# Setup phase of a quantised two-path convolution: host-side weight layout, weight sums on TensorE, and the order of the setup work

A Trainium2 kernel in raw Bass, reviewed for correctness before it was run.

## The reference

~~~python
import numpy as np
import jax
import jax.numpy as jnp
def _softmax(x, axis=-1):
    return jax.nn.softmax(x, axis=axis)
def _gelu(x):
    return jax.nn.gelu(x, approximate=True)
def _silu(x):
    return jax.nn.silu(x)
def _sigmoid(x):
    return jax.nn.sigmoid(x)
def _layernorm(x, axis=-1, eps=1e-5):
    m = jnp.mean(x, axis=axis, keepdims=True)
    v = jnp.var(x, axis=axis, keepdims=True)
    return (x - m) / jnp.sqrt(v + eps)
def _scatter_add(tgt, idx, src, axis=0):
    return tgt.at[idx].add(src)
def _segment_sum(src, seg, n):
    return jax.ops.segment_sum(src, seg, n)
kernel_name = 'mk_conv_seq_d1_conv_nchw128_1a1f66'
def setup_inputs(seed: int = 0):
    np.random.seed(seed)
    _w = jnp.asarray
    def _rec_inputs():
        import jax
        import jax.numpy as jnp
        _gk = jax.random.key(seed)
        x = -0.0003957 + 1 * jax.random.normal(jax.random.fold_in(_gk, 1), (32, 128, 56, 56), jnp.float32)
        return x
    x = _rec_inputs()
    def _L0_conv_setup():
        import jax, jax.numpy as jnp
        import numpy as np
        POOL_K = 8
        THRESH = 0.05
        EPS = 1e-05
        def _round_ste(x):
            return x + jax.lax.stop_gradient(jnp.round(x) - x)
        def _quant_act_uint(x, scale, bits):
            n = 2.0 ** bits - 1.0
            return jnp.clip(_round_ste(x / scale), 0.0, n) * scale
        def _quant_weight_per_oc(w, bits):
            n = 2.0 ** (bits - 1) - 1.0
            s = jnp.max(jnp.abs(w), axis=(1, 2, 3), keepdims=True) / n
            return jnp.clip(_round_ste(w / s), -n, n) * s
        def _conv(x, w):
            return jax.lax.conv_general_dilated(x, w, window_strides=(1, 1), padding=((1, 1), (1, 1)), dimension_numbers=('NCHW', 'OIHW', 'NCHW'))
        def _predictor_mask(x):
            B, C, H, W = x.shape
            pooled = x.reshape(B, C, H // POOL_K, POOL_K, W // POOL_K, POOL_K).mean(axis=(3, 5))
            m = pooled >= THRESH
            m = jnp.repeat(jnp.repeat(m, POOL_K, axis=2), POOL_K, axis=3)
            return jax.lax.stop_gradient(m)
        key = jax.random.key(seed)
        k1, k2, k3 = jax.random.split(key, 3)
        x = jax.random.normal(k1, (32, 128, 56, 56), jnp.float32)
        w_high = jax.random.normal(k2, (128, 128, 3, 3), jnp.float32) * 0.05
        w_low = jax.random.normal(k3, (128, 128, 3, 3), jnp.float32) * 0.05
        return {'x': x, 'w_high': w_high, 'w_low': w_low, 'act_scale_high': jnp.float32(0.02), 'act_scale_low': jnp.float32(0.04)}
    _L0_conv_all = _L0_conv_setup()
    _L0_conv_in = {k: v for k, v in _L0_conv_all.items() if k in ('w_high', 'w_low', 'act_scale_high', 'act_scale_low', )}
    del _L0_conv_all
    return {
        "x": x,
        "L0_conv_w_high": _L0_conv_in["w_high"],
        "L0_conv_w_low": _L0_conv_in["w_low"],
        "L0_conv_act_scale_high": _L0_conv_in["act_scale_high"],
        "L0_conv_act_scale_low": _L0_conv_in["act_scale_low"],
    }
def reference(x, L0_conv_w_high, L0_conv_w_low, L0_conv_act_scale_high, L0_conv_act_scale_low):
    import jax
    import jax.numpy as jnp
    def _L0_conv_ref(x, w_high, w_low, act_scale_high, act_scale_low):
        import jax, jax.numpy as jnp
        import numpy as np
        POOL_K = 8
        THRESH = 0.05
        EPS = 1e-05
        def _round_ste(x):
            return x + jax.lax.stop_gradient(jnp.round(x) - x)
        def _quant_act_uint(x, scale, bits):
            n = 2.0 ** bits - 1.0
            return jnp.clip(_round_ste(x / scale), 0.0, n) * scale
        def _quant_weight_per_oc(w, bits):
            n = 2.0 ** (bits - 1) - 1.0
            s = jnp.max(jnp.abs(w), axis=(1, 2, 3), keepdims=True) / n
            return jnp.clip(_round_ste(w / s), -n, n) * s
        def _conv(x, w):
            return jax.lax.conv_general_dilated(x, w, window_strides=(1, 1), padding=((1, 1), (1, 1)), dimension_numbers=('NCHW', 'OIHW', 'NCHW'))
        def _predictor_mask(x):
            B, C, H, W = x.shape
            pooled = x.reshape(B, C, H // POOL_K, POOL_K, W // POOL_K, POOL_K).mean(axis=(3, 5))
            m = pooled >= THRESH
            m = jnp.repeat(jnp.repeat(m, POOL_K, axis=2), POOL_K, axis=3)
            return jax.lax.stop_gradient(m)
        mask = _predictor_mask(x)
        x_high = jnp.where(mask, x, EPS)
        x_low = jnp.where(mask, EPS, x)
        y_high = _conv(_quant_act_uint(x_high, act_scale_high, 8), _quant_weight_per_oc(w_high, 8))
        y_low = _conv(_quant_act_uint(x_low, act_scale_low, 4), _quant_weight_per_oc(w_low, 4))
        return y_high + y_low
    def _gn(v, G=32, eps=1e-5):
        B_, C_, H_, W_ = v.shape
        g = v.reshape(B_, G, C_ // G, H_, W_)
        m = jnp.mean(g, axis=(2, 3, 4), keepdims=True)
        s = jnp.var(g, axis=(2, 3, 4), keepdims=True)
        return ((g - m) / jnp.sqrt(s + eps)).reshape(v.shape)
    def _ln_c(v, eps=1e-6):
        m = jnp.mean(v, axis=1, keepdims=True)
        s = jnp.var(v, axis=1, keepdims=True)
        return (v - m) / jnp.sqrt(s + eps)
    def _ln_t(v, eps=1e-5):
        m = jnp.mean(v, axis=-1, keepdims=True)
        s = jnp.var(v, axis=-1, keepdims=True)
        return (v - m) / jnp.sqrt(s + eps)
    def _to_tokens(v):
        B_, C_, H_, W_ = v.shape
        return v.reshape(B_, C_, H_ * W_).transpose(0, 2, 1)
    def _from_tokens(t, like):
        B_, C_, H_, W_ = like.shape
        return t.transpose(0, 2, 1).reshape(B_, C_, H_, W_)
    x = _L0_conv_ref(x, L0_conv_w_high, L0_conv_w_low, L0_conv_act_scale_high, L0_conv_act_scale_low)
    return x
_drawn_inputs = setup_inputs
def setup_inputs(seed=0):
    import zlib
    import numpy as np
    out = dict(_drawn_inputs(seed))
    spreads = {}
    factors = {}
    for name, (base, spread) in spreads.items():
        noise = np.random.default_rng([zlib.crc32(name.encode()), seed]).standard_normal(out[name].shape)
        drawn = base * np.exp(spread * noise) if base else spread * noise
        out[name] = jnp.asarray(drawn.astype(out[name].dtype))
    for name, factor in factors.items():
        out[name] = (out[name] * factor).astype(out[name].dtype)
    return out
~~~

## The kernel before

This version passed the check below.

~~~python
from contextlib import ExitStack
import concourse.bass as bass
from concourse import mybir
ALU = mybir.AluOpType
ACT = mybir.ActivationFunctionType
AX = mybir.AxisListType
F32 = mybir.dt.float32
F16 = mybir.dt.float16
I16 = mybir.dt.int16
U8 = mybir.dt.uint8
POOL = 8
THRESH = 0.05
EPS = 1e-5
TAPS = 9
BITS = {"h": (8, 8), "l": (4, 4)}
def conv_program(nc, x, w_high, w_low, scale_high, scale_low, y):
    B, C, H, W = x.shape
    OC = w_high.shape[0]
    P = 128
    assert C == P and OC == P and H == 56 and W % POOL == 0 and B % 2 == 0 and B >= 6
    BY, BX = H // POOL, W // POOL
    HW = H * W
    ROWS = POOL
    N = ROWS * W
    assert N <= 512
    PITCH = W + 2
    PLANE = (H + 2) * PITCH + 4
    PAIRS = 4
    BANDS = (("direct", 16), ("winograd", 0), ("direct", 40), ("winograd", 24), ("direct", 48))
    WINO = [row for kind, row in BANDS if kind == "winograd"]
    NW = len(WINO)
    WSTEP = (WINO[1] - WINO[0]) * PITCH
    UNITS = [(row, j) for kind, row in BANDS for j in ((None,) if kind == "direct" else range(4))]
    NU = len(UNITS)
    FIRST_STORE = 24
    FIRST_APPLY = 4
    POOL_PARTS = ((0, 1), (1, 2), (2, 3), (3, BY))
    HALVED = BY - 3
    EXTRA = 2 * 3
    MATS = TAPS + EXTRA
    BORDERS = 2 * 6
    xd = x.rearrange("b c h w -> b c (h w)")
    yd = y.rearrange("b c h w -> b c (h w)")
    with ExitStack() as ctx:
        def sb(name, shape, dt):
            return ctx.enter_context(nc.sbuf_tensor(name, shape, dt))
        def sem(name):
            return ctx.enter_context(nc.semaphore(name))
        psum = ctx.enter_context(nc.psum_tensor("psum", [P, 2 * PAIRS, 512], F32))
        xbuf = [sb(f"xbuf{p}", [P, HW], F32) for p in range(2)]
        ybuf = [sb(f"ybuf{p}", [P, HW], F32) for p in range(2)]
        rounded = {k: sb(f"rounded_{k}", [P, HW], t) for k, t in (("h", U8), ("l", I16))}
        clipped = {k: sb(f"clipped_{k}", [P, HW], F16) for k in "hl"}
        plane = {k: [sb(f"plane_{k}{p}", [P, PLANE], F16) for p in range(2)] for k in "hl"}
        v03 = {k: [sb(f"v03_{k}{p}", [P, NW, (2 * ROWS + 1) * PITCH + 4], F16) for p in range(2)] for k in "hl"}
        v1 = {k: [sb(f"v1_{k}{p}", [P, NW, ROWS * PITCH + 4], F16) for p in range(2)] for k in "hl"}
        v2 = {k: [sb(f"v2_{k}{p}", [P, NW, ROWS * PITCH + 4], F16) for p in range(2)] for k in "hl"}
        half_sum = sb("half_sum", [P, HALVED, POOL // 2 * W], F32)
        pooled = sb("pooled", [P, BY * BX], F32)
        chosen = {k: sb(f"chosen_{k}", [P, BY * BX], F16) for k in "hl"}
        mask = {k: sb(f"mask_{k}", [P, BY, W], F16) for k in "hl"}
        parts = [sb(f"parts{w}", [P, 4, N], F32) for w in range(NW)]
        sums = [sb(f"sums{w}", [P, 2, N], F32) for w in range(NW)]
        PART_AT = (0, 2, 3, 1)
        wraw = {k: sb(f"wraw_{k}", [P, C, TAPS], F32) for k in "hl"}
        wint = {k: sb(f"wint_{k}", [P, C, TAPS], I16) for k in "hl"}
        wq = {k: sb(f"wq_{k}", [P, MATS, C], F16) for k in "hl"}
        half_g = sb("half_g", [P, TAPS, C], F16)
        half_g02 = sb("half_g02", [P, 3, C], F16)
        wT = {k: sb(f"wT_{k}", [P, MATS, OC], F16) for k in "hl"}
        ident = sb("ident", [P, P], F16)
        zero = sb("zero", [P, 1], F16)
        warm = sb("warm", [P, 1], F16)
        act_scale = {k: sb(f"act_scale_{k}", [P, 1], F32) for k in "hl"}
        inv_act = {k: sb(f"inv_act_{k}", [P, 1], F32) for k in "hl"}
        eps_int = {k: sb(f"eps_int_{k}", [P, 1], I16) for k in "hl"}
        q_eps = {k: sb(f"q_eps_{k}", [P, 1], F32) for k in "hl"}
        neg_q_eps = {k: sb(f"neg_q_eps_{k}", [P, 1], F32) for k in "hl"}
        w_max = {k: sb(f"w_max_{k}", [P, 1], F32) for k in "hl"}
        w_scale = {k: sb(f"w_scale_{k}", [P, 1], F32) for k in "hl"}
        w_inv = {k: sb(f"w_inv_{k}", [P, 1], F32) for k in "hl"}
        w_sum = {k: sb(f"w_sum_{k}", [P, 1], F32) for k in "hl"}
        out_scale = {k: sb(f"out_scale_{k}", [P, 1], F32) for k in "hl"}
        neg_out_scale = {k: sb(f"neg_out_scale_{k}", [P, 1], F32) for k in "hl"}
        bias_part = {k: sb(f"bias_part_{k}", [P, 1], F32) for k in "hl"}
        bias = sb("bias", [P, 1], F32)
        s_scales = sem("scales_loaded")
        s_w = {k: sem(f"w_loaded_{k}") for k in "hl"}
        s_ident = sem("ident_ready")
        s_chain = {e: sem(f"setup_chain_{e}") for e in ("vector", "gpsimd")}
        s_w_inv = {k: sem(f"w_inv_ready_{k}") for k in "hl"}
        s_act = sem("act_scales_ready")
        s_border = [sem(f"borders_ready{p}") for p in range(2)]
        s_out_scales = sem("out_scales_ready")
        s_wq = {k: sem(f"wq_ready_{k}") for k in "hl"}
        s_wt = {k: sem(f"w_transposed_{k}") for k in "hl"}
        s_wT = {k: sem(f"wT_ready_{k}") for k in "hl"}
        s_x = [sem(f"x_loaded{p}") for p in range(2)]
        s_half = sem("half_sums_ready")
        s_pooled = sem("x_pooled")
        s_chosen = sem("blocks_chosen")
        s_mask = sem("masks_ready")
        s_round = {k: sem(f"rounded_ready_{k}") for k in "hl"}
        s_clip = {k: sem(f"clipped_ready_{k}") for k in "hl"}
        s_plane = {k: sem(f"plane_ready_{k}") for k in "hl"}
        s_v = {k: sem(f"v_ready_{k}") for k in "hl"}
        s_high = sem("high_product")
        s_low = sem("low_product")
        s_part = sem("high_scaled")
        s_both = sem("both_scaled")
        s_sums = sem("sums_ready")
        s_merged = sem("band_merged")
        s_last_sums = sem("last_sums_ready")
        s_last_merged = sem("last_band_merged")
        s_stored = [sem(f"y_stored{p}") for p in range(2)]
        block = ctx.enter_context(nc.Block())
        def rows(buf, at, count, step=1):
            return buf[:, at:at + count * step * PITCH].rearrange("p (h s w) -> p h s w", s=step, w=PITCH)[:, :, 0, 0:W]
        def moving(k, p, row, j, t):
            if j is None:
                return rows(plane[k][p], (row + t // 3) * PITCH + 1 + t % 3, ROWS)
            w = WINO.index(row)
            if j in (1, 2):
                return rows((v1, v2)[j - 1][k][p][:, w, :], 1 + t, ROWS)
            return rows(v03[k][p][:, w, :], (j // 3) * PITCH + 1 + t, ROWS, 2)
        def stationary(k, j, t):
            if j is None:
                return wT[k][:, t, :]
            return wT[k][:, {0: 0, 1: TAPS, 2: TAPS + 3, 3: 6}[j] + t, :]
        def first_image(n):
            return isinstance(n, int) and n == 0
        def early(n):
            return isinstance(n, int) and n < 2
        def loaded(i):
            return 16 * i + 16
        def over_images(eng, body):
            body(0, 0, 2)
            body(0, 1, 2)
            with eng.Fori(1, B // 2 - 1) as i:
                body(i, 0, 2)
                body(i, 1, 2)
            body(B // 2 - 1, 0, 1)
            body(B // 2 - 1, 1, 0)
        TURN_BANK = {"h": 2 * PAIRS - 4, "l": 2 * PAIRS - 2}
        def setup_link(eng, name):
            count = [0]
            def link(ins):
                count[0] += 1
                ins.then_inc(s_chain[name], 1)
                eng.wait_ge(s_chain[name], count[0])
            return link
        def integer_weights(eng, ops, link, k):
            top = 2.0 ** (BITS[k][1] - 1) - 1.0
            eng.wait_ge(s_w_inv[k], 1)
            link(ops.tensor_scalar(wint[k][:, :, :], wraw[k][:, :, :], w_inv[k][:, 0:1], 1.0, ALU.mult, ALU.mult))
            ops.tensor_scalar(wq[k][:, 0:TAPS, :].rearrange("p t c -> p c t"), wint[k][:, :, :], top, -top,
                              ALU.min, ALU.max).then_inc(s_wq[k], 1)
            eng.wait_ge(s_wq[k], 1)
            if k == "l":
                eng.wait_ge(s_wq["h"], 3)
            link(ops.tensor_scalar(half_g[:, :, :], wq[k][:, 0:TAPS, :], 0.5, 1.0, ALU.mult, ALU.mult))
            link(ops.tensor_tensor(half_g02[:, :, :], half_g[:, 0:3, :], half_g[:, 6:9, :], ALU.add))
            for m, op in enumerate((ALU.add, ALU.subtract)):
                at = TAPS + 3 * m
                ops.tensor_tensor(wq[k][:, at:at + 3, :], half_g02[:, :, :], half_g[:, 3:6, :], op
                                  ).then_inc(s_wq[k], 1)
        def merge(eng, ops, p, w, summed, summed_count, merged):
            for e, op in enumerate((ALU.add, ALU.subtract)):
                ops.tensor_tensor(sums[w][:, e, :], parts[w][:, PART_AT[1], :], parts[w][:, PART_AT[2], :], op
                                  ).then_inc(summed, 1)
            eng.wait_ge(summed, summed_count)
            out = ybuf[p][:, WINO[w] * W:(WINO[w] + 2 * ROWS) * W]
            ops.tensor_tensor(out.rearrange("p (h e w) -> p e h w", e=2, w=W),
                              parts[w][:, 0:2, :].rearrange("p e (h w) -> p e h w", w=W),
                              sums[w][:, :, :].rearrange("p e (h w) -> p e h w", w=W), ALU.add
                              ).then_inc(merged, 1)
        @block.sync
        def _(sp):
            for k, scale in (("h", scale_high), ("l", scale_low)):
                sp.dma_start(act_scale[k][:, :], scale.to_broadcast([P, 1])).then_inc(s_scales, 16)
            for k, w in (("h", w_high), ("l", w_low)):
                sp.dma_start(wraw[k][:, :, :].rearrange("p c t -> p (c t)"),
                             w.rearrange("o c a b -> o (c a b)")).then_inc(s_w[k], 16)
            for p in range(2):
                sp.dma_start(xbuf[p][:, :], xd[p, :, :]).then_inc(s_x[p], 16)
            def load(i, p):
                n = 2 * (i - 1) + p
                sp.wait_ge(s_pooled, held(i, len(POOL_PARTS) * (n + 1)))
                sp.wait_ge(s_round["l"], held(i, 2 * n + 2))
                sp.wait_ge(s_round["h"], held(i, 2 * n + 2))
                sp.dma_start(xbuf[p][:, :], xd[bass.ds(2 * i + p, 1), :, :].rearrange("b c n -> (b c) n")
                             ).then_inc(s_x[p], 16)
            def held(i, value):
                return value if isinstance(i, int) else sp.snap(value)
            def step(i, p, ahead, last=False):
                n = 2 * i + p
                cut = FIRST_STORE * W
                all_units, all_bands = held(i, n * NU + NU), held(i, n * NW + NW)
                sp.wait_ge(s_merged, n * NW + 1)
                sp.dma_start(yd[bass.ds(n, 1), :, 0:cut].rearrange("b c n -> (b c) n"),
                             ybuf[p][:, 0:cut]).then_inc(s_stored[p], 16)
                if ahead:
                    load(i + 1 + p, 1 - p)
                if not last:
                    sp.wait_ge(s_merged, all_bands)
                    sp.wait_ge(s_both, all_units)
                    sp.dma_start(yd[bass.ds(n, 1), :, cut:HW].rearrange("b c n -> (b c) n"),
                                 ybuf[p][:, cut:HW]).then_inc(s_stored[p], 16)
                else:
                    tail = BANDS[-1][1] * W
                    sp.wait_ge(s_last_merged, 1)
                    sp.dma_start(yd[n, :, cut:tail], ybuf[p][:, cut:tail]).then_inc(s_stored[p], 16)
                    sp.wait_ge(s_both, all_units)
                    sp.dma_start(yd[n, :, tail:HW], ybuf[p][:, tail:HW]).then_inc(s_stored[p], 16)
            load(1, 0)
            with sp.Fori(0, B // 2 - 2) as i:
                step(i, 0, True)
                step(i, 1, True)
            step(B // 2 - 2, 0, True)
            step(B // 2 - 2, 1, False)
            step(B // 2 - 1, 0, False)
            step(B // 2 - 1, 1, False, last=True)
            sp.wait_ge(s_stored[0], 32 * (B // 2))
            sp.wait_ge(s_stored[1], 32 * (B // 2) + 16)
        @block.gpsimd
        def _(pool):
            nc.gpsimd.memset(zero[:, :], 0.0).then_inc(s_ident, 1)
            nc.gpsimd.memset(ident[:, :], 0.0).then_inc(s_ident, 1)
            pool.wait_ge(s_ident, 2)
            nc.gpsimd.affine_select(out=ident[:, :], in_=ident[:, :], compare_op=ALU.not_equal, fill=1.0,
                                    base=0, pattern=[[-1, P]], channel_multiplier=1).then_inc(s_ident, 1)
            pool.wait_ge(s_act, 1)
            def borders(p):
                for k in "hl":
                    top = plane[k][p][:, 0:PITCH + 2]
                    sides = plane[k][p][:, 2 * PITCH:(H + 1) * PITCH].rearrange("p (h w) -> p h w", w=PITCH)[:, :, 0:2]
                    bottom = plane[k][p][:, (H + 1) * PITCH:PLANE]
                    for part in (top, sides, bottom):
                        shape = list(part.shape)
                        src = zero[:, :].to_broadcast(shape) if len(shape) == 2 else \
                            zero[:, :].unsqueeze(2).to_broadcast(shape)
                        nc.gpsimd.tensor_scalar(part, src, neg_q_eps[k][:, 0:1], 1.0, ALU.add, ALU.mult
                                                ).then_inc(s_border[p], 1)
                    for buf, at in ((v03, 2 * ROWS * PITCH), (v2, ROWS * PITCH)):
                        nc.gpsimd.memset(buf[k][p][:, :, at:at + 2], 0.0).then_inc(s_border[p], 1)
                    closing = v1[k][p][:, :, ROWS * PITCH:ROWS * PITCH + 2]
                    nc.gpsimd.tensor_scalar(closing, zero[:, :].unsqueeze(2).to_broadcast(list(closing.shape)),
                                            neg_q_eps[k][:, 0:1], 2.0, ALU.add, ALU.mult).then_inc(s_border[p], 1)
            def half_sums(i, p):
                n = 2 * i + p
                pool.wait_ge(s_x[p], loaded(i))
                if not first_image(n):
                    pool.wait_ge(s_pooled, len(POOL_PARTS) * n)
                halves = xbuf[p][:, (BY - HALVED) * POOL * W:HW].rearrange("p (a y w) -> p a y w", a=HALVED, y=2)
                nc.gpsimd.tensor_tensor(half_sum[:, :, :], halves[:, :, 0, :], halves[:, :, 1, :], ALU.add
                                        ).then_inc(s_half, 1)
            def merge_band(n, p, w):
                pool.wait_ge(s_both, n * NU + UNITS.index((WINO[w], 3)) + 1)
                if not first_image(n):
                    pool.wait_ge(s_merged, (n - 1) * NW + w + 1)
                merge(pool, nc.gpsimd, p, w, s_sums, 2 * (n * NW + w + 1), s_merged)
            borders(0)
            integer_weights(pool, nc.gpsimd, setup_link(pool, "gpsimd"), "l")
            half_sums(0, 0)
            borders(1)
            half_sums(0, 1)
            def body(i, p, after):
                n = 2 * i + p
                if not early(n):
                    pool.wait_ge(s_stored[p], 32 * i)
                merge_band(n, p, 0)
                if after == 2:
                    half_sums(i + 1, p)
                if after:
                    merge_band(n, p, 1)
            over_images(pool, body)
        @block.tensor
        def _(pe):
            pe.wait_ge(s_ident, 3)
            def turn_weights(k):
                pe.wait_ge(s_wq[k], 3)
                for t in range(MATS):
                    bank = psum[:, TURN_BANK[k] + t // 8, :].bitcast(F16)
                    last = nc.tensor.transpose(bank[:, (t % 8) * OC:(t % 8 + 1) * OC], wq[k][:, t, :], ident[:, :])
                    if t == 7 or t == MATS - 1:
                        last.then_inc(s_wt[k], 1)
            turn_weights("h")
            turn_weights("l")
            def body(i, p, _):
                n = 2 * i + p
                for u, (row, j) in enumerate(UNITS):
                    pair = u % PAIRS
                    back = PAIRS if u >= PAIRS else NU - max(c for c in range(NU) if c % PAIRS == pair) + u
                    if u >= PAIRS or not first_image(n):
                        pe.wait_ge(s_both, n * NU + u - back + 1)
                    for k, done in (("h", s_high), ("l", s_low)):
                        if u == 0:
                            if first_image(n):
                                pe.wait_ge(s_wT[k], 2)
                            if early(n):
                                pe.wait_ge(s_border[p], BORDERS)
                            pe.wait_ge(s_plane[k], 2 * n + 2)
                        if j == 0 and row == WINO[0]:
                            pe.wait_ge(s_v[k], 3 * n + 3)
                        count = TAPS if j is None else 3
                        for t in range(count):
                            last = nc.tensor.matmul(psum[:, 2 * pair + (k == "l"), 0:N], stationary(k, j, t),
                                                    moving(k, p, row, j, t), start=(t == 0), stop=(t == count - 1))
                        last.then_inc(done, 1)
            over_images(pe, body)
        @block.scalar
        def _(act):
            def cut(part):
                at = FIRST_APPLY * POOL * W
                return slice(0, at) if part == 0 else slice(at, HW)
            def quantise(k, i, p, part):
                n = 2 * i + p
                if part == 0:
                    act.wait_ge(s_x[p], loaded(i))
                    if not first_image(n):
                        act.wait_ge(s_clip[k], 2 * n)
                nc.scalar.activation(rounded[k][:, cut(part)], xbuf[p][:, cut(part)], ACT.Relu,
                                     scale=inv_act[k][:, 0:1]).then_inc(s_round[k], 1)
            def shift_high(n, part):
                act.wait_ge(s_round["h"], 2 * n + part + 1)
                if part == 0 and not first_image(n):
                    act.wait_ge(s_plane["h"], 2 * n)
                nc.scalar.activation(clipped["h"][:, cut(part)], rounded["h"][:, cut(part)], ACT.Identity,
                                     bias=neg_q_eps["h"][:, 0:1]).then_inc(s_clip["h"], 1)
            def masks(n):
                act.wait_ge(s_chosen, 2 * n + 2)
                for k in "hl":
                    if not first_image(n):
                        act.wait_ge(s_plane[k], 2 * n)
                    nc.scalar.copy(mask[k][:, :, :].rearrange("p a (b x) -> p (a b) x", x=POOL),
                                   chosen[k][:, :].unsqueeze(2).to_broadcast([P, BY * BX, POOL])
                                   ).then_inc(s_mask, 1)
            def turned_weights(k):
                for m, (t0, t1) in enumerate(((0, 8), (8, MATS))):
                    act.wait_ge(s_wt[k], m + 1)
                    bank = psum[:, TURN_BANK[k] + m, :].bitcast(F16)
                    nc.scalar.copy(wT[k][:, t0:t1, :], bank[:, 0:(t1 - t0) * OC].rearrange("p (t o) -> p t o", o=OC)
                                   ).then_inc(s_wT[k], 1)
            act.wait_ge(s_ident, 2)
            nc.scalar.activation(warm[:, :], zero[:, :], ACT.Relu)
            act.wait_ge(s_act, 1)
            turned_weights("h")
            for part in range(2):
                quantise("h", 0, 0, part)
            shift_high(0, 0)
            masks(0)
            shift_high(0, 1)
            turned_weights("l")
            for part in range(2):
                quantise("l", 0, 1, part)
            act.wait_ge(s_out_scales, 1)
            def next_image(u, i, p):
                if u == 0:
                    masks(2 * i + p)
                    quantise("h", i, p, 0)
                    quantise("h", i, p, 1)
                if u == 3:
                    shift_high(2 * i + p, 0)
                if u == 5:
                    shift_high(2 * i + p, 1)
            def second_next_image(u, i, p):
                if u == 8:
                    quantise("l", i, p, 0)
                if u == 10:
                    quantise("l", i, p, 1)
            def body(i, p, after):
                n = 2 * i + p
                for u, (row, j) in enumerate(UNITS):
                    if after:
                        next_image(u, i + p, 1 - p)
                    if after == 2:
                        second_next_image(u, i + 1, p)
                    if u == 0 and not early(n):
                        act.wait_ge(s_stored[p], 32 * i)
                    if j == 0 and not first_image(n):
                        act.wait_ge(s_merged, (n - 1) * NW + WINO.index(row) + 1)
                    dst = ybuf[p][:, row * W:row * W + N] if j is None else parts[WINO.index(row)][:, PART_AT[j], :]
                    act.wait_ge(s_high, n * NU + u + 1)
                    nc.scalar.activation(dst, psum[:, 2 * (u % PAIRS), 0:N], ACT.Identity,
                                         bias=0.0 if j in (1, 2) else bias[:, 0:1],
                                         scale=(neg_out_scale if j == 3 else out_scale)["h"][:, 0:1]
                                         ).then_inc(s_part, 1)
            over_images(act, body)
        @block.vector
        def _(dve):
            link = setup_link(dve, "vector")
            dve.wait_ge(s_scales, 32)
            for k in "hl":
                top = 2.0 ** BITS[k][0] - 1.0
                link(nc.vector.reciprocal(inv_act[k][:, :], act_scale[k][:, :]))
                link(nc.vector.tensor_scalar(eps_int[k][:, :], inv_act[k][:, :], EPS, 0.0, ALU.mult, ALU.max))
                link(nc.vector.tensor_scalar(q_eps[k][:, :], eps_int[k][:, :], top, None, ALU.min))
                last = nc.vector.tensor_scalar(neg_q_eps[k][:, :], q_eps[k][:, :], -1.0, None, ALU.mult)
                if k == "h":
                    link(last)
                else:
                    last.then_inc(s_act, 1)
            def weight_scales(k):
                dve.wait_ge(s_w[k], 16)
                link(nc.vector.tensor_reduce(w_max[k][:, :], wraw[k][:, :, :].rearrange("p c t -> p (c t)"), AX.X,
                                             ALU.max, apply_absolute_value=True))
                link(nc.vector.tensor_scalar(w_scale[k][:, :], w_max[k][:, :], 1.0 / (2.0 ** (BITS[k][1] - 1) - 1.0),
                                             None, ALU.mult))
                nc.vector.reciprocal(w_inv[k][:, :], w_scale[k][:, :]).then_inc(s_w_inv[k], 1)
            def output_scales(k):
                dve.wait_ge(s_wq[k], 3)
                link(nc.vector.tensor_reduce(w_sum[k][:, :], wq[k][:, 0:TAPS, :].rearrange("p t c -> p (t c)"), AX.X,
                                             ALU.add))
                link(nc.vector.tensor_tensor(out_scale[k][:, :], w_scale[k][:, :], act_scale[k][:, :], ALU.mult))
                link(nc.vector.tensor_scalar(neg_out_scale[k][:, :], out_scale[k][:, :], -1.0, None, ALU.mult))
                link(nc.vector.tensor_tensor(bias_part[k][:, :], w_sum[k][:, :], q_eps[k][:, :], ALU.mult))
                link(nc.vector.tensor_tensor(bias_part[k][:, :], bias_part[k][:, :], out_scale[k][:, :], ALU.mult))
            def pool_image(i, p, part):
                a0, a1 = POOL_PARTS[part]
                if part == 0:
                    dve.wait_ge(s_x[p], loaded(i))
                if a1 == BY:
                    dve.wait_ge(s_half, 2 * i + p + 1)
                    blocks = half_sum[:, :, :].rearrange("p a (y b x) -> p a b y x", b=BX, x=POOL)
                else:
                    blocks = xbuf[p][:, a0 * POOL * W:a1 * POOL * W].rearrange(
                        "p (a y b x) -> p a b y x", y=POOL, b=BX, x=POOL)
                nc.vector.tensor_reduce(pooled[:, a0 * BX:a1 * BX].rearrange("p (a b) -> p a b", b=BX), blocks,
                                        AX.XY, ALU.add).then_inc(s_pooled, 1)
            def choose(n):
                dve.wait_ge(s_pooled, len(POOL_PARTS) * (n + 1))
                if not first_image(n):
                    dve.wait_ge(s_mask, 2 * n)
                for k, op in (("h", ALU.is_ge), ("l", ALU.is_lt)):
                    nc.vector.tensor_scalar(chosen[k][:, :], pooled[:, :], 1.0 / POOL ** 2, THRESH, ALU.mult, op
                                            ).then_inc(s_chosen, 1)
            def clip_low(n):
                dve.wait_ge(s_round["l"], 2 * n + 2)
                nc.vector.tensor_scalar(clipped["l"][:, :], rounded["l"][:, :], 2.0 ** BITS["l"][0] - 1.0,
                                        q_eps["l"][:, 0:1], ALU.min, ALU.subtract).then_inc(s_clip["l"], 2)
            def apply_mask(k, n, p, part):
                a0, a1 = ((0, FIRST_APPLY), (FIRST_APPLY, BY))[part]
                if part == 0:
                    dve.wait_ge(s_clip[k], 2 * n + 2)
                    dve.wait_ge(s_mask, 2 * n + 2)
                    if not early(n):
                        dve.wait_ge(s_low, (n - 1) * NU)
                inside = rows(plane[k][p], PITCH + 2 + a0 * POOL * PITCH, (a1 - a0) * POOL)
                nc.vector.tensor_tensor(
                    inside.rearrange("p (a y) w -> p a y w", y=POOL),
                    clipped[k][:, a0 * POOL * W:a1 * POOL * W].rearrange("p (a y w) -> p a y w", y=POOL, w=W),
                    mask[k][:, a0:a1, :].unsqueeze(2).to_broadcast([P, a1 - a0, POOL, W]),
                    ALU.mult).then_inc(s_plane[k], 1)
            def transform(k, n, p, which):
                dve.wait_ge(s_plane[k], 2 * n + 2)
                def source(r, count, step):
                    flat = plane[k][p][:, :]
                    at = (WINO[0] + r) * PITCH
                    if step == 1:
                        return bass.AP(flat.tensor, flat.offset + at, [list(flat.ap[0]), [WSTEP, NW], [1, count * PITCH]])
                    return bass.AP(flat.tensor, flat.offset + at,
                                   [list(flat.ap[0]), [WSTEP, NW], [step * PITCH, count], [1, PITCH]])
                if which == 0:
                    nc.vector.tensor_tensor(v03[k][p][:, :, 0:2 * ROWS * PITCH], source(0, 2 * ROWS, 1),
                                            source(2, 2 * ROWS, 1), ALU.subtract).then_inc(s_v[k], 1)
                else:
                    dst, op = ((v1, ALU.add), (v2, ALU.subtract))[which - 1]
                    nc.vector.tensor_tensor(
                        dst[k][p][:, :, 0:ROWS * PITCH].rearrange("p b (h w) -> p b h w", w=PITCH),
                        source(2, ROWS, 2), source(1, ROWS, 2), op).then_inc(s_v[k], 1)
            weight_scales("h")
            integer_weights(dve, nc.vector, link, "h")
            weight_scales("l")
            for part in range(len(POOL_PARTS)):
                pool_image(0, 0, part)
            choose(0)
            nc.vector.tensor_scalar(rounded["l"][:, :], xbuf[0][:, :], inv_act["l"][:, 0:1], 0.0, ALU.mult, ALU.max
                                    ).then_inc(s_round["l"], 2)
            clip_low(0)
            for k in "hl":
                for part in range(2):
                    apply_mask(k, 0, 0, part)
            dve.wait_ge(s_border[0], BORDERS)
            for k in "hl":
                for which in range(3):
                    transform(k, 0, 0, which)
                output_scales(k)
            nc.vector.tensor_tensor(bias[:, :], bias_part["h"][:, :], bias_part["l"][:, :], ALU.add
                                    ).then_inc(s_out_scales, 1)
            for part in range(len(POOL_PARTS)):
                pool_image(0, 1, part)
            choose(1)
            def next_image(u, i, p):
                m = 2 * i + p
                if u == 0:
                    clip_low(m)
                    apply_mask("l", m, p, 0)
                    apply_mask("l", m, p, 1)
                if u in (1, 2):
                    transform("l", m, p, u)
                if u == 5:
                    apply_mask("h", m, p, 0)
                    apply_mask("h", m, p, 1)
                    transform("h", m, p, 0)
                if u in (6, 7):
                    transform("h", m, p, u - 5)
                if u == 10:
                    transform("l", m, p, 0)
            def second_next_image(u, i, p):
                if u in (3, 4):
                    pool_image(i, p, u - 3)
                if u in (8, 9):
                    pool_image(i, p, u - 6)
                if u == 10:
                    choose(2 * i + p)
            def body(i, p, after):
                n = 2 * i + p
                for u, (row, j) in enumerate(UNITS):
                    if after == 2:
                        second_next_image(u, i + 1, p)
                    if after:
                        next_image(u, i + p, 1 - p)
                    dve.wait_ge(s_low, n * NU + u + 1)
                    dve.wait_ge(s_part, n * NU + u + 1)
                    part = ybuf[p][:, row * W:row * W + N] if j is None else parts[WINO.index(row)][:, PART_AT[j], :]
                    nc.vector.scalar_tensor_tensor(part, psum[:, 2 * (u % PAIRS) + 1, 0:N],
                                                   (neg_out_scale if j == 3 else out_scale)["l"][:, 0:1],
                                                   part, ALU.mult, ALU.add).then_inc(s_both, 1)
                    if not after and (row, j) == (WINO[-1], 3):
                        merge_last(n, p)
            def merge_last(n, p):
                w = NW - 1
                dve.wait_ge(s_both, n * NU + UNITS.index((WINO[w], 3)) + 1)
                dve.wait_ge(s_merged, (n - 1) * NW + w + 1)
                merge(dve, nc.vector, p, w, s_last_sums, 2, s_last_merged)
            over_images(dve, body)
def kernel(x, L0_conv_w_high, L0_conv_w_low, L0_conv_act_scale_high, L0_conv_act_scale_low):
    import numpy as np
    import concourse.bacc as bacc
    from concourse.bass_utils import run_bass_kernel_spmd
    nc = bacc.Bacc("TRN2", target_bir_lowering=False, num_devices=1)
    arrays, args = {}, []
    for name, a in (("x", x), ("w_high", L0_conv_w_high), ("w_low", L0_conv_w_low),
                    ("act_scale_high", L0_conv_act_scale_high), ("act_scale_low", L0_conv_act_scale_low)):
        a = np.ascontiguousarray(a)
        if a.ndim < 2:
            a = a.reshape(1, 1)
        arrays[name] = a
        args.append(nc.dram_tensor(name, a.shape, mybir.dt.from_np(a.dtype), kind="ExternalInput").ap())
    b, _, h, w = arrays["x"].shape
    y = nc.dram_tensor("y", (b, arrays["w_high"].shape[0], h, w), F32, kind="ExternalOutput").ap()
    conv_program(nc, *args, y)
    result = run_bass_kernel_spmd(nc, [arrays], core_ids=[0])
    return result.results[0]["y"]
~~~

## The change

The change shortens the setup before the first image. The host now hands the weights over as output channel, tap, input channel, so quantising them reads and writes contiguous runs. The per-channel weight sum for the bias moves from a VectorE reduction to nine small TensorE matmuls of the turned weights against a column of ones, accumulated in an unused column of a PSUM bank. GpSimd takes the first image's half sums earlier, ScalarE makes the masks earlier, and VectorE computes the output scales after both transforms.

~~~diff
--- before.py
+++ after.py
@@ -61,10 +61,10 @@
         mask = {k: sb(f"mask_{k}", [P, BY, W], F16) for k in "hl"}
         parts = [sb(f"parts{w}", [P, 4, N], F32) for w in range(NW)]
         sums = [sb(f"sums{w}", [P, 2, N], F32) for w in range(NW)]
         PART_AT = (0, 2, 3, 1)
-        wraw = {k: sb(f"wraw_{k}", [P, C, TAPS], F32) for k in "hl"}
-        wint = {k: sb(f"wint_{k}", [P, C, TAPS], I16) for k in "hl"}
+        wraw = {k: sb(f"wraw_{k}", [P, TAPS, C], F32) for k in "hl"}
+        wint = {k: sb(f"wint_{k}", [P, TAPS, C], I16) for k in "hl"}
         wq = {k: sb(f"wq_{k}", [P, MATS, C], F16) for k in "hl"}
         half_g = sb("half_g", [P, TAPS, C], F16)
         half_g02 = sb("half_g02", [P, 3, C], F16)
         wT = {k: sb(f"wT_{k}", [P, MATS, OC], F16) for k in "hl"}
@@ -78,9 +78,9 @@
         neg_q_eps = {k: sb(f"neg_q_eps_{k}", [P, 1], F32) for k in "hl"}
         w_max = {k: sb(f"w_max_{k}", [P, 1], F32) for k in "hl"}
         w_scale = {k: sb(f"w_scale_{k}", [P, 1], F32) for k in "hl"}
         w_inv = {k: sb(f"w_inv_{k}", [P, 1], F32) for k in "hl"}
-        w_sum = {k: sb(f"w_sum_{k}", [P, 1], F32) for k in "hl"}
+        ones = sb("ones", [P, 1], F16)
         out_scale = {k: sb(f"out_scale_{k}", [P, 1], F32) for k in "hl"}
         neg_out_scale = {k: sb(f"neg_out_scale_{k}", [P, 1], F32) for k in "hl"}
         bias_part = {k: sb(f"bias_part_{k}", [P, 1], F32) for k in "hl"}
         bias = sb("bias", [P, 1], F32)
@@ -90,8 +90,9 @@
         s_chain = {e: sem(f"setup_chain_{e}") for e in ("vector", "gpsimd")}
         s_w_inv = {k: sem(f"w_inv_ready_{k}") for k in "hl"}
         s_act = sem("act_scales_ready")
         s_border = [sem(f"borders_ready{p}") for p in range(2)]
+        s_w_sum = {k: sem(f"w_sum_ready_{k}") for k in "hl"}
         s_out_scales = sem("out_scales_ready")
         s_wq = {k: sem(f"wq_ready_{k}") for k in "hl"}
         s_wt = {k: sem(f"w_transposed_{k}") for k in "hl"}
         s_wT = {k: sem(f"wT_ready_{k}") for k in "hl"}
@@ -141,8 +142,9 @@
                 body(i, 1, 2)
             body(B // 2 - 1, 0, 1)
             body(B // 2 - 1, 1, 0)
         TURN_BANK = {"h": 2 * PAIRS - 4, "l": 2 * PAIRS - 2}
+        w_sum = {k: psum[:, TURN_BANK[k] + 1, 500:501] for k in "hl"}
         def setup_link(eng, name):
             count = [0]
             def link(ins):
                 count[0] += 1
@@ -152,9 +154,9 @@
         def integer_weights(eng, ops, link, k):
             top = 2.0 ** (BITS[k][1] - 1) - 1.0
             eng.wait_ge(s_w_inv[k], 1)
             link(ops.tensor_scalar(wint[k][:, :, :], wraw[k][:, :, :], w_inv[k][:, 0:1], 1.0, ALU.mult, ALU.mult))
-            ops.tensor_scalar(wq[k][:, 0:TAPS, :].rearrange("p t c -> p c t"), wint[k][:, :, :], top, -top,
+            ops.tensor_scalar(wq[k][:, 0:TAPS, :], wint[k][:, :, :], top, -top,
                               ALU.min, ALU.max).then_inc(s_wq[k], 1)
             eng.wait_ge(s_wq[k], 1)
             if k == "l":
                 eng.wait_ge(s_wq["h"], 3)
@@ -178,10 +180,9 @@
         def _(sp):
             for k, scale in (("h", scale_high), ("l", scale_low)):
                 sp.dma_start(act_scale[k][:, :], scale.to_broadcast([P, 1])).then_inc(s_scales, 16)
             for k, w in (("h", w_high), ("l", w_low)):
-                sp.dma_start(wraw[k][:, :, :].rearrange("p c t -> p (c t)"),
-                             w.rearrange("o c a b -> o (c a b)")).then_inc(s_w[k], 16)
+                sp.dma_start(wraw[k][:, :, :], w).then_inc(s_w[k], 16)
             for p in range(2):
                 sp.dma_start(xbuf[p][:, :], xd[p, :, :]).then_inc(s_x[p], 16)
             def load(i, p):
                 n = 2 * (i - 1) + p
@@ -224,10 +225,11 @@
             sp.wait_ge(s_stored[1], 32 * (B // 2) + 16)
         @block.gpsimd
         def _(pool):
             nc.gpsimd.memset(zero[:, :], 0.0).then_inc(s_ident, 1)
+            nc.gpsimd.memset(ones[:, :], 1.0).then_inc(s_ident, 1)
             nc.gpsimd.memset(ident[:, :], 0.0).then_inc(s_ident, 1)
-            pool.wait_ge(s_ident, 2)
+            pool.wait_ge(s_ident, 3)
             nc.gpsimd.affine_select(out=ident[:, :], in_=ident[:, :], compare_op=ALU.not_equal, fill=1.0,
                                     base=0, pattern=[[-1, P]], channel_multiplier=1).then_inc(s_ident, 1)
             pool.wait_ge(s_act, 1)
             def borders(p):
@@ -259,10 +261,10 @@
                 if not first_image(n):
                     pool.wait_ge(s_merged, (n - 1) * NW + w + 1)
                 merge(pool, nc.gpsimd, p, w, s_sums, 2 * (n * NW + w + 1), s_merged)
             borders(0)
+            half_sums(0, 0)
             integer_weights(pool, nc.gpsimd, setup_link(pool, "gpsimd"), "l")
-            half_sums(0, 0)
             borders(1)
             half_sums(0, 1)
             def body(i, p, after):
                 n = 2 * i + p
@@ -275,29 +277,36 @@
                     merge_band(n, p, 1)
             over_images(pool, body)
         @block.tensor
         def _(pe):
-            pe.wait_ge(s_ident, 3)
+            pe.wait_ge(s_ident, 4)
             def turn_weights(k):
                 pe.wait_ge(s_wq[k], 3)
                 for t in range(MATS):
                     bank = psum[:, TURN_BANK[k] + t // 8, :].bitcast(F16)
                     last = nc.tensor.transpose(bank[:, (t % 8) * OC:(t % 8 + 1) * OC], wq[k][:, t, :], ident[:, :])
                     if t == 7 or t == MATS - 1:
                         last.then_inc(s_wt[k], 1)
+            def sum_weights(k):
+                pe.wait_ge(s_wT[k], 2)
+                for t in range(TAPS):
+                    last = nc.tensor.matmul(w_sum[k], wT[k][:, t, :], ones[:, :], start=(t == 0), stop=(t == TAPS - 1))
+                last.then_inc(s_w_sum[k], 1)
             turn_weights("h")
+            sum_weights("h")
             turn_weights("l")
+            sum_weights("l")
             def body(i, p, _):
                 n = 2 * i + p
                 for u, (row, j) in enumerate(UNITS):
                     pair = u % PAIRS
                     back = PAIRS if u >= PAIRS else NU - max(c for c in range(NU) if c % PAIRS == pair) + u
                     if u >= PAIRS or not first_image(n):
                         pe.wait_ge(s_both, n * NU + u - back + 1)
+                    if first_image(n) and 2 * pair >= min(TURN_BANK.values()):
+                        pe.wait_ge(s_out_scales, 1)
                     for k, done in (("h", s_high), ("l", s_low)):
                         if u == 0:
-                            if first_image(n):
-                                pe.wait_ge(s_wT[k], 2)
                             if early(n):
                                 pe.wait_ge(s_border[p], BORDERS)
                             pe.wait_ge(s_plane[k], 2 * n + 2)
                         if j == 0 and row == WINO[0]:
@@ -340,17 +349,17 @@
                     act.wait_ge(s_wt[k], m + 1)
                     bank = psum[:, TURN_BANK[k] + m, :].bitcast(F16)
                     nc.scalar.copy(wT[k][:, t0:t1, :], bank[:, 0:(t1 - t0) * OC].rearrange("p (t o) -> p t o", o=OC)
                                    ).then_inc(s_wT[k], 1)
-            act.wait_ge(s_ident, 2)
+            act.wait_ge(s_ident, 3)
             nc.scalar.activation(warm[:, :], zero[:, :], ACT.Relu)
             act.wait_ge(s_act, 1)
             turned_weights("h")
             for part in range(2):
                 quantise("h", 0, 0, part)
-            shift_high(0, 0)
             masks(0)
-            shift_high(0, 1)
+            for part in range(2):
+                shift_high(0, part)
             turned_weights("l")
             for part in range(2):
                 quantise("l", 0, 1, part)
             act.wait_ge(s_out_scales, 1)
@@ -401,20 +410,18 @@
                 else:
                     last.then_inc(s_act, 1)
             def weight_scales(k):
                 dve.wait_ge(s_w[k], 16)
-                link(nc.vector.tensor_reduce(w_max[k][:, :], wraw[k][:, :, :].rearrange("p c t -> p (c t)"), AX.X,
+                link(nc.vector.tensor_reduce(w_max[k][:, :], wraw[k][:, :, :].rearrange("p t c -> p (t c)"), AX.X,
                                              ALU.max, apply_absolute_value=True))
                 link(nc.vector.tensor_scalar(w_scale[k][:, :], w_max[k][:, :], 1.0 / (2.0 ** (BITS[k][1] - 1) - 1.0),
                                              None, ALU.mult))
                 nc.vector.reciprocal(w_inv[k][:, :], w_scale[k][:, :]).then_inc(s_w_inv[k], 1)
             def output_scales(k):
-                dve.wait_ge(s_wq[k], 3)
-                link(nc.vector.tensor_reduce(w_sum[k][:, :], wq[k][:, 0:TAPS, :].rearrange("p t c -> p (t c)"), AX.X,
-                                             ALU.add))
                 link(nc.vector.tensor_tensor(out_scale[k][:, :], w_scale[k][:, :], act_scale[k][:, :], ALU.mult))
                 link(nc.vector.tensor_scalar(neg_out_scale[k][:, :], out_scale[k][:, :], -1.0, None, ALU.mult))
-                link(nc.vector.tensor_tensor(bias_part[k][:, :], w_sum[k][:, :], q_eps[k][:, :], ALU.mult))
+                dve.wait_ge(s_w_sum[k], 1)
+                link(nc.vector.tensor_tensor(bias_part[k][:, :], w_sum[k], q_eps[k][:, :], ALU.mult))
                 link(nc.vector.tensor_tensor(bias_part[k][:, :], bias_part[k][:, :], out_scale[k][:, :], ALU.mult))
             def pool_image(i, p, part):
                 a0, a1 = POOL_PARTS[part]
                 if part == 0:
@@ -483,8 +490,9 @@
             dve.wait_ge(s_border[0], BORDERS)
             for k in "hl":
                 for which in range(3):
                     transform(k, 0, 0, which)
+            for k in "hl":
                 output_scales(k)
             nc.vector.tensor_tensor(bias[:, :], bias_part["h"][:, :], bias_part["l"][:, :], ALU.add
                                     ).then_inc(s_out_scales, 1)
             for part in range(len(POOL_PARTS)):
@@ -541,8 +549,10 @@
     nc = bacc.Bacc("TRN2", target_bir_lowering=False, num_devices=1)
     arrays, args = {}, []
     for name, a in (("x", x), ("w_high", L0_conv_w_high), ("w_low", L0_conv_w_low),
                     ("act_scale_high", L0_conv_act_scale_high), ("act_scale_low", L0_conv_act_scale_low)):
+        if a.ndim == 4 and name != "x":
+            a = np.transpose(a, (0, 2, 3, 1)).reshape(a.shape[0], TAPS, a.shape[1])
         a = np.ascontiguousarray(a)
         if a.ndim < 2:
             a = a.reshape(1, 1)
         arrays[name] = a
~~~

## The check

The check is the build for the chip, then a run in the instruction-level simulator with its race detector on. The run must end, and the outputs must be finite and agree with the reference within bounds. The ways it can end:

A. it passes
B. a data race: two accesses to the same memory (SBUF, PSUM or DRAM) that nothing orders, a PSUM bank conflict among them
C. a semaphore race: a wait that different increments can meet, or an increment or clear that is not ordered with a wait and can change what the wait sees
D. deadlock or hang: instructions wait on each other for ever, whether the build finds the cycle, the simulator stops, or the run times out
E. NaN or inf turns up in an output or on the way
F. wrong values: finite, but they differ from the reference by more than the check allows
G. a read of memory that was never written or still holds another tile's data, or an access out of bounds
H. the build refuses the kernel: no space, an operand or instruction that the hardware rules do not allow, or a check of the builder such as low-precision accumulation
I. the chip stops the program with an error

## The review, before the run

**PSUM for the sums (least trusted place).** `w_sum` is `psum[:, TURN_BANK[k] + 1, 500:501]`, which is bank 5 for "h" and bank 7 for "l".
- The second turning bank holds transposes t = 8..14. That is 7 × 128 fp16, or fp32 columns 0..447, so column 500 is free and ends at byte 2004 of 2048.
- The writer is `sum_weights`. It first does `pe.wait_ge(s_wT[k], 2)`, so both ScalarE copies out of the turning banks have finished before a matmul touches the bank. The start flag clears that bank's written bits when nobody needs them.
- The nine matmuls form one group with start at t = 0 and stop at t = 8. No other matmul enters the bank between them, and `turn_weights("l")` uses banks 6 and 7 while the "h" sum waits in bank 5.
- The reader is VectorE, after `dve.wait_ge(s_w_sum[k], 1)`. It takes one PSUM input.
- The next writer is the first image's unit 2 or 3. Units 0 and 1 use banks 0 to 3. Pairs 2 and 3 satisfy `2 * pair >= min(TURN_BANK.values())` (4 and 6 against 4) and wait for `s_out_scales`. That increment follows both linked `bias_part` reads, so bank reuse is ordered.

**Removed waits.** The `s_wT` waits at u = 0 are gone. `sum_weights("h")` and `sum_weights("l")` make the same waits earlier on the same engine, which also covers reuse of banks 4 and 6. VectorE's `s_wq` wait is gone because VectorE no longer reads `wq` there.

**Deadlock.**
- The TensorE chain is turn h, sum h, turn l, sum l.
- Sum h needs ScalarE's `turned_weights("h")`, the first real work there after `s_act`.
- Turn l needs GpSimd's `integer_weights`. That needs `s_w_inv["l"]`, which VectorE gives without waiting on TensorE.
- Sum l needs ScalarE past `masks(0)`. That needs `choose(0)`, which needs `half_sums(0, 0)`, now ahead of `integer_weights` on GpSimd and waiting only for the x load.
- VectorE's `apply_mask` needs masks and, for "h", the clips of `shift_high`, which ScalarE issues before `turned_weights("l")`; the "l" clip is VectorE's own `clip_low(0)`. VectorE first waits on TensorE in `output_scales`.
- TensorE's new wait at unit 2 needs only work that precedes any conv unit. There is no cycle.

**Semaphore counts.** `s_ident` gets three memset increments, then a fourth from `affine_select` issued after `pool.wait_ge(s_ident, 3)`. ScalarE's wait for 3 therefore means all three memsets, and TensorE's wait for 4 means everything, `ones` included. `s_w_sum[k]` has one increment and one wait. `s_out_scales` has one increment and two waiting engines. `s_chain` still counts in issue order. No loop count changes.

**Buffers in flight.** The early half sum reads `xbuf[0]`. The reload waits for `s_pooled` at 4, whose last part waited for `s_half`. `half_g` passes from VectorE to GpSimd after `s_wq["h"]` reaches 3. In ScalarE's new order, both `shift_high` parts still wait for their own `s_round` counts.

**Layout.** The host transpose (0, 2, 3, 1) with reshape gives tap = 3a + b, the same index the old `(c a b)` layout gave. `wraw`, `wint` and `wq[:, 0:TAPS, :]` are all [128, 9, 128]. The maximum over "(t c)" covers the same elements. `w_high.shape[0]` is still 128 for `OC` and for y. The scalars still get their (1, 1) shape.

**Values.** `wT[k][:, t, :]` is [C, OC], so the product with `ones` is [OC, 1], one sum per output-channel partition as the bias needs. The sums are integers of at most 1152 × 127 = 146,304, exact in fp32. All 128 partitions of the column are written before the read.

**Build.** The matmul has fp16 operands, an fp32 output and one moving column. SBUF use shrinks slightly and two semaphores are added. No operand breaks a rule in view.

Chances: A 91%, B 3%, C 1%, D 1%, E 0.5%, F 1%, G 0.5%, H 1.5%, I 0.5%.

Forecast: A.

## The result

The version passed the check.

## Which parts matter

Each of these was run through the same check:

- the change without its part at lines 182 to 264 (from `sp.dma_start(wraw[k][:, :, :].rearrange("p c t -> p (c t)"),`) of the kernel before: was refused by the build ("ValueError: Input dims and shape must have the same length. input_dims = [["o"], ["c"], ["a"], ["b"]], input_shape = [128, 9, 128] /   line 562, in kernel: conv_program(nc, *args, y) /   line 179, in conv_program: @block.sync")
- the change without its part at lines 279 to 299 (from `pe.wait_ge(s_ident, 3)`) of the kernel before: failed with a data race ("RaceCondition: Single-core race (core 0) / READ(ident) without proper synchronization with prior op WRITE(ident) which is Pool instruction #9, but this READ is only synchronized with Pool instructions through #7. / Prior Instruction I-188 :  PL TensorScalarAffineSelect out=[dt.float16@ident_set:[[128, 128], [1, 128]]] in=[R[Pool_val_1065353216_189], dt.float16@ident_set:[[128, 128], [1, 128]]] base=0 pattern=[[-1, 128]] channel_multiplier=1 compare_op=AluOpType.not_equal fill_value=nan  update:S[ident_ready]++1")

## Why

The version passed, and in the code each risky place below is either ordered by a line or ruled out by the numbers. Two of the places are decided by runs with a part left out. The others rest on reading the code.

**The identity count (decided by a run).** The new `ones` memset adds a third memset increment on `s_ident`. Pool waits with `pool.wait_ge(s_ident, 3)` before `affine_select`, and `affine_select` then adds the fourth. TensorE therefore needs `pe.wait_ge(s_ident, 4)`. With the TensorE part left out, the old wait for 3 stayed, and the three memsets alone satisfy it. The check then failed with "READ(ident) without proper synchronization with prior op WRITE(ident) which is Pool instruction #9". The part left out also holds `sum_weights` and the `s_out_scales` wait; the message names only `ident`, so that run says nothing about those. The same wait for 4 also covers `ones`, which `sum_weights` reads. ScalarE's wait for 3 can be met only by the three memsets, so `zero` is written before the warm-up reads it.

**The weight layout (decided by a run).** The host now passes weights of shape [128, 9, 128], and the load is `sp.dma_start(wraw[k][:, :, :], w)`. With the part that holds this load left out, the build refused the old four-axis rearrange: "input_shape = [128, 9, 128]". That run stopped at the build, so it says nothing about the other lines of the same part, such as the `ones` memset or the earlier `half_sums(0, 0)`. The values keep their meaning because the transpose (0, 2, 3, 1) makes tap 3a + b, the index that `t // 3` and `t % 3` use in `moving`.

**The sum's place in PSUM (by reading).**
- The sums sit in column 500 of banks 5 and 7. The turned weights there are seven blocks of 128 fp16, which are fp32 columns 0 to 447.
- `pe.wait_ge(s_wT[k], 2)` puts both ScalarE copies ahead of the nine matmuls. No other TensorE write enters that bank during the group.
- The skill's page "PSUM — Partial Sum Buffer" says a first matmul clears the written bits of its whole bank over the written quadrants, and not the data. That is harmless here, because the copies are done and nothing else accumulates in the bank.

**Reuse by the first image (by reading).** Unit 2 writes banks 4 and 5, and unit 3 writes banks 6 and 7. For the first image these units skip the `s_both` wait, since u is below `PAIRS`. Their earlier waits on `s_plane` and `s_v` are met on VectorE before `output_scales` runs. Only `pe.wait_ge(s_out_scales, 1)` holds TensorE back until VectorE has read both sums. Dropping that line alone would leave the read of `w_sum` unordered against the new products (not run).

**No cycle (by reading).**
- TensorE's turn of "l" needs GpSimd's quantised weights, which need VectorE's `s_w_inv["l"]` and the "h" weights. VectorE gives both before it waits on TensorE.
- TensorE's sum of "l" needs ScalarE past `masks(0)`. That needs `choose(0)`, which needs `half_sums(0, 0)`, which needs the x load and the borders before it.
- VectorE's first direct wait on TensorE is inside `output_scales`, after all transforms of the first image. Before that it depends on TensorE through ScalarE, whose `masks(0)` follows `turned_weights("h")`; the turn of "h" needs only the identity and the "h" weights, which VectorE has given by then.

**Numbers.** `wT[k][:, t, :]` has input channels on partitions, so the product with `ones` is one sum per output channel. Its magnitude is at most 1152 × 127 = 146,304, exact in fp32.

**What the evidence does not settle.** No run isolates the `s_out_scales` wait, the choice of column 500, the earlier half sums, the new ScalarE order or the grouping of `output_scales`. No timing is shown, so any gain from the change is open.

## On a chip

The simulator pass leaves open how the setup runs on a chip: whether it is faster, and whether TensorE, ScalarE and VectorE stay out of each other's way in banks 4 to 7. The skill's PSUM page says two engines in one bank and quadrant at once raise an error and can return wrong data; the waits in the code keep them apart, but no chip run is shown.

## The review in hindsight

The forecast of A was right. The step that a run bears out most directly was counting `s_ident`: "three memset increments, then a fourth from `affine_select`", with TensorE's wait for 4 meaning everything. The run without the TensorE part shows that this count carries weight, since the old wait for 3 left the read of `ident` unordered with its last write.

The review also traced the bank reuse to its line, naming `pe.wait_ge(s_out_scales, 1)` and the VectorE reads it follows, and it walked the waits across the engines to close the deadlock question. It called the PSUM sums the least trusted place. No run tests that place by itself, so that ranking is neither confirmed nor refuted.

One thin spot: the layout paragraph checks the tap order and the SBUF shapes but does not say that the load had to change together with the host array. The build refusal shows that this pairing is needed; `sp.dma_start(wraw[k][:, :, :], w)` with its [128, 9, 128] source closes it.

## What to carry to other kernels

When an instruction is added that increments a shared semaphore, recount every wait on that semaphore on every engine: one stale threshold here left the read of `ident` unordered with its last write. When the host changes an array's shape, change each access that names its axes in the same step, and check the axis order by hand: the old rearrange was refused at build here because its number of axes no longer fitted, and a permutation that keeps the number of axes would not trip that check. When a small result is placed in a spare column of a PSUM bank, treat the whole bank as in use, since the skill's PSUM page puts the clearing of written bits and the collisions at bank and quadrant and not at the address.
